# A change to a kernel

A Trainium2 kernel in raw Bass. Each change is traced through the code before it is run; then its result is given, and at the end why.

## The inputs

From the reference program:

~~~python
kernel_name = 'mk_sandwich_d1_jaxref_r4_9d045a'
~~~

The reference program's inputs, by name, type and shape:

~~~text
L0_attn_x: float32 [8, 1024, 256]
L0_attn_W_in: float32 [1024, 256]
L0_attn_conv_w: float32 [512, 1, 4]
L0_attn_conv_b: float32 [512]
L0_attn_Wx: float32 [96, 512]
L0_attn_Wdt: float32 [512, 64]
L0_attn_b_dt: float32 [512]
L0_attn_A_log: float32 [512, 16]
L0_attn_Dp: float32 [512]
L0_attn_conv_w_b: float32 [512, 1, 4]
L0_attn_conv_b_b: float32 [512]
L0_attn_Wx_b: float32 [96, 512]
L0_attn_Wdt_b: float32 [512, 64]
L0_attn_b_dt_b: float32 [512]
L0_attn_A_log_b: float32 [512, 16]
L0_attn_Dp_b: float32 [512]
L0_attn_W_out: float32 [256, 512]
L0_ffn_router_w: float32 [256, 8]
L0_ffn_router_b: float32 [8]
L0_ffn_sw1: float32 [256, 512]
L0_ffn_sb1: float32 [512]
L0_ffn_sw2: float32 [512, 256]
L0_ffn_sb2: float32 [256]
L0_ffn_rw1: float32 [8, 256, 512]
L0_ffn_rb1: float32 [8, 512]
L0_ffn_rw2: float32 [8, 512, 256]
L0_ffn_rb2: float32 [8, 256]
~~~

## The kernel

This version passes the check below. Parts that the changes do not touch are left out, as marked.

~~~python
from collections import defaultdict
from contextlib import ExitStack
import concourse.bass as bass
from concourse import mybir
F32 = mybir.dt.float32
ALU = mybir.AluOpType
ACT = mybir.ActivationFunctionType
AX_X = mybir.AxisListType.X
P = 128
BANK = 512
TAPS = 4
EPS = 1e-5
DMA_RING_BYTES = 1024
N_DECAY = 3
N_DRIVE = 3
N_B_ROW = 2
N_H_T = 3
N_SIDE = 5
N_EW = 3
CHAN_CONV_W, CHAN_CONV_B, CHAN_B_DT, CHAN_D, CHAN_A = 0, 4, 5, 6, 7
class Plan:
    def __init__(self):
        self.slots = defaultdict(list)
        self.at = {}
    def put(self, engine, slot, piece, *index):
        self.slots[engine, slot].append((piece, index))
    def close(self, first, end):
        self.first, self.end = first, end
        for (engine, slot) in self.slots:
            assert first <= slot < end, (engine, slot)
        count = defaultdict(int)
        for engine in ("pe", "dve", "act", "pool", "sp"):
            for slot in range(first, end):
                for piece, index in self.slots[engine, slot]:
                    count[piece] += 1
                    assert (piece, index) not in self.at, (piece, index)
                    self.at[piece, index] = count[piece]
    def nth(self, piece, *index):
        return self.at[piece, index]
    def of(self, engine, slot):
        return self.slots[engine, slot]
    def spread(self, steps, start, end):
        total = sum(cost for cost, _ in steps)
        spent = 0.0
        for cost, pieces in steps:
            slot = start + int(spent * (end - start) / total)
            for lag, engine, piece, *index in pieces:
                self.put(engine, slot + lag, piece, *index)
            spent += cost
class Waiter:
    def __init__(self, engine):
        self.e = engine
        self.known = {}
    def wait_ge(self, sem, value):
        if value > self.known.get(id(sem), 0):
            self.e.wait_ge(sem, value)
            self.known[id(sem)] = value
def norm_steps(kind, index, tiles):
    steps = [(0.7, [(0, "dve", "ln_stats", kind, index, j)]) for j in range(tiles // 2)]
    steps.append((0.7, [(0, "dve", "ln_var", kind, index), (0, "pool", "ln_rstd", kind, index)]))
    steps.append((0.7, []))
    steps += [(0.7, [(0, "dve", "ln_apply", kind, index, j)]) for j in range(tiles // 2)]
    return steps
# ... lines 64 to 103 left out
def mix_steps(b, EC, NH, HC, TB, DC, NX, QB, NB):
# ... lines 105 to 107 left out
    for s in range(NH):
# ... lines 109 to 115 left out
        for c in range(EC):
            j = s * EC + c
            pieces = [(0, "pe", "y_turn", b, s, c), (1, "dve", "y_add", b, s, c), (1, "pool", "gate", b, s, c)]
            if j + 2 < NH * EC:
                pieces.append((1, "sp", "dx_half_load", b, j + 2))
# ... lines 121 to 125 left out
    steps += [(0.7, []), (0.7, [])]
    steps += norm_steps("post", b, TB)
    steps += [(0.7, [(0, "dve", "res_add", b, j)]) for j in range(TB // 2)]
    steps.append((0.3, [(0, "sp", "x1_store", b)]))
    steps += norm_steps("pre", b, TB)
    for c in range(DC):
        for s in range(NH):
            steps.append((0.7, [(0, "pe", "xn2_turn", b, c, s), (1, "act", "xn2_copy", b, c, s)]))
    steps += [(0.7, [])]
    routing = [(1.5, [(0, "pe", "router_mm", b)]),
               (0.5, [(0, "dve", "peak", b), (0, "act", "probs", b)]), (0.7, []),
               (0.5, [(0, "dve", "top1", b)]), (0.5, [(0, "dve", "top2", b)])]
    for q in range(TB // QB):
        routing.append((0.7, [(0, "pe", "mix_turn", b, q), (1, "act", "mix_copy", b, q)]))
    experts = []
    for x in range(NX):
        for g in range(NH):
            for m in range(HC):
                pieces = [(0, "pe", "h1_mm", b, x, g, m), (1, "act", "h1_bias", b, x, g, m)]
                if g == 0 and m == 0:
                    pieces = [(0, "sp", "ew_load", 2 * (b * NX + x) + 1)] + pieces
                if g == NH - 1 and m == HC - 1:
                    pieces.append((1, "sp", "ew_load", 2 * (b * NX + x) + 2))
                if m == HC - 1:
                    pieces.append((1, "act", "gelu", b, x, g))
                experts.append((2.0, pieces))
        for g in range(NH):
            for q in range(QB):
                experts.append((2.0, [(2, "pe", "eo_mm", b, x, g, q), (3, "dve", "eo_add", b, x, g, q)]))
    while routing or experts:
        if routing:
            steps.append(routing.pop(0))
# ... lines 158 to 165 left out
def mamba_moe(nc, x, w_in_t, chan, wx_t, wdt_t, w_out_t, router_w, router_b, w1, b1_t, w2, b2, out):
    NB, L, D = x.shape
    ED = w_out_t.shape[0]
    DTR = wdt_t.shape[1]
    NP = wx_t.shape[2]
    N = (NP - DTR) // 2
    NX = w1.shape[0]
    E = router_w.shape[1]
    H = w1.shape[2]
    NCH = chan.shape[1] // 2
    DC, EC, HC, TB, NH = D // P, ED // P, H // P, L // P, L // BANK
    QB = BANK // P
    assert ED == BANK and H == BANK and L % BANK == 0 and D % P == 0
    PAD = TAPS
    XZW = L + 2 * PAD
    UNITS = N * EC
    NW = 2 * NB
    NU = NW * UNITS
    TILES = N * TB
    plan = Plan()
    slot = 0
    head = prepare_steps(0, EC, NH, DC)
    first = -2 * len(head) - 40
    for i, (_, pieces) in enumerate(head):
        for lag, engine, piece, *index in pieces:
            plan.put(engine, first + 2 * i + lag, piece, *index)
    for w in range(NW):
        for c in range(EC):
            u = 2 * (w * UNITS + c)
            for s in range(NH):
                plan.put("pe", u - 12, "dt_mm", w, c, s)
                plan.put("act", u - 10, "dt_bias", w, c, s)
            plan.put("act", u - 8, "softplus", w, c)
            plan.put("dve", u - 6, "delta", w, c)
            plan.put("pool", u - 6, "u_mul", w, c)
        for n in range(N):
            gn = w * N + n
            plan.put("sp", max(2 * EC * (gn - 1) - 4, -10) if gn else -10, "b_row_load", gn)
        if w + 1 < NW:
            begin = 2 * (w * UNITS + (6 if w % 2 else 2))
            plan.spread(prepare_steps(w + 1, EC, NH, DC), begin, 2 * ((w + 1) * UNITS - 8) - 18)
    for b in range(NB):
        for j in range(TB):
            plan.put("sp", 2 * EC + ((2 * b + 1) * N + N - 1) * TB + j, "y_dump", b, j)
    plan.put("sp", first, "ew_load", 0)
    for b in range(NB - 1):
        begin = 2 * (2 * (b + 1) * UNITS + EC)
        plan.spread(mix_steps(b, EC, NH, HC, TB, DC, NX, QB, NB), begin, begin + 4 * UNITS - 24)
    tail = mix_steps(NB - 1, EC, NH, HC, TB, DC, NX, QB, NB)
    for i, (_, pieces) in enumerate(tail):
# ... lines 216 to 218 left out
    nth = plan.nth
# ... lines 220 to 234 left out
    ctx = ExitStack()
    with ctx:
        def sb(name, shape):
            return ctx.enter_context(nc.sbuf_tensor(name, shape, F32))
        def sem(name):
            return ctx.enter_context(nc.semaphore(name))
        w_in_sb = sb("w_in_sb", [P, DC, 2 * ED])
        wx_sb = sb("wx_sb", [P, 2, EC, NP])
        wdt_sb = sb("wdt_sb", [DTR, 2, ED])
        w_out_sb = sb("w_out_sb", [P, EC, D])
        chan_sb = sb("chan_sb", [P, EC, 2 * NCH])
# ... lines 246 to 250 left out
        b2_sb = sb("b2_sb", [NX, D])
        rank = sb("rank", [P, TB, E])
        minus_half = sb("minus_half", [P, TB])
        expert_w = sb("expert_w", [P, N_EW, DC * H])
        xu = sb("xu", [P, 2, EC, L])
        delta = sb("delta", [P, EC, L])
        h = sb("h", [P, 2, EC, L])
        b_row = sb("b_row", [P, N_B_ROW, L])
        drive = sb("drive", [P, N_DRIVE, L])
        decay = sb("decay", [P, N_DECAY, L])
        y = sb("y", [P, TB, ED])
        xn_t = sb("xn_t", [P, DC, L])
        dbc = sb("dbc", [NP, L])
        c_col = sb("c_col", [P, 2, TB, N])
        xn2_t = sb("xn2_t", [P, DC, L])
        acc = sb("acc", [P, TB, D])
        work = sb("work", [P, 2 * HC * BANK + L])
        prep_work = sb("prep_work", [P, L + XZW])
        norm_scratch = [(sb(f"stats{i}", [P, TB, 6]), sb(f"mv{i}", [P, TB, 2]), sb(f"rstd{i}", [P, TB]))
# ... lines 270 to 273 left out
        cand = sb("cand", [P, TB, E])
        peak = sb("peak", [P, TB])
        mix = sb("mix", [P, TB, NX])
        half = HC * BANK
        prep_half = prep_work[:, 0:L]
        prep_tokens = prep_half.rearrange("p (b d) -> p b d", d=D)
        xz_pad = prep_work[:, L:L + XZW]
        dx_buf = [prep_half, xz_pad[:, PAD:PAD + L]]
        tokens = work[:, 0:TB * D].rearrange("p (b d) -> p b d", b=TB)
        z_half = work[:, 0:half].rearrange("p (c t) -> p c t", c=EC)
        y_half = work[:, half:2 * half].rearrange("p (q e) -> p q e", q=QB)
        dx_half = work[:, 2 * half:2 * half + 2 * BANK].rearrange("p (k t) -> p k t", k=2)
        h1 = work[:, 0:2 * half].rearrange("p (g m t) -> p g m t", g=2, m=HC)
        mix_t = work[0:NX, 2 * half:2 * half + L]
        h_t = [ctx.enter_context(nc.psum_tensor(f"h_t{i}", [P, ED], F32)) for i in range(N_H_T)]
        side = [ctx.enter_context(nc.psum_tensor(f"side{i}", [P, BANK], F32)) for i in range(N_SIDE)]
        b_dram = nc.dram_tensor("b_dram", [2, N, L], F32, kind="Internal").ap()
        xn_dram = nc.dram_tensor("xn_dram", [2, P, DC * L], F32, kind="Internal").ap()
        xz_dram = nc.dram_tensor("xz_dram", [EC, P, L], F32, kind="Internal").ap()
        dx_dram = nc.dram_tensor("dx_dram", [2, EC, P, L], F32, kind="Internal").ap()
        y_dram = nc.dram_tensor("y_dram", [L, ED], F32, kind="Internal").ap()
        x1_dram = nc.dram_tensor("x1_dram", [P, TB * D], F32, kind="Internal").ap()
        done = {piece: sem("s_" + piece) for piece in sorted({p for p, _ in plan.at})
                if piece not in ("b_row_load", "y_dump", "ew_load", "dx_half_load", "dx_load", "dx_store")}
        const_in = sem("const_in")
        pool_set = sem("pool_set")
        ident_set = sem("ident_set")
        neg_a_set = sem("neg_a_set")
        decay_made = sem("decay_made")
        drive_made = sem("drive_made")
        scanned = sem("scanned")
        turned = sem("turned")
        summed = sem("summed")
        soft_step = sem("soft_step")
        var_step = sem("var_step")
        route_step = sem("route_step")
        b_row_in = [sem(f"b_row_in{i}") for i in range(N_B_ROW)]
        y_dumped = [sem(f"y_dumped{i}") for i in range(TB)]
        ew_in = [sem(f"ew_in{i}") for i in range(N_EW)]
        dx_half_in = [sem(f"dx_half_in{i}") for i in range(2)]
        dx_in = [sem(f"dx_in{i}") for i in range(2)]
        dx_out = [sem(f"dx_out{i}") for i in range(2)]
        N_CONST = 11
        consts_there = 16 * N_CONST
        def chan_col(d, c, k):
            return chan_sb[:, c, d * NCH + k:d * NCH + k + 1]
        def norm_io(kind, index):
            if kind == "prep":
                return prep_tokens, prep_tokens, norm_scratch[0]
            return acc, (tokens if kind == "pre" else acc), norm_scratch[1]
        def norm_last(kind, index):
            return nth("ln_apply", kind, index, 1 if kind == "prep" else TB // 2 - 1)
        def pe_program(pe):
            def free_bank(piece, index):
                if (piece, index) in bank_before:
                    reader, its = bank_before[piece, index]
                    pe.wait_ge(done[reader], nth(reader, *its))
                return side[bank_of[piece, index]]
            def turn_tile(i):
                gn, tb = divmod(i, TB)
                pe.wait_ge(ident_set, 2)
                pe.wait_ge(scanned, (gn + 1) * EC)
                if i >= N_H_T:
                    pe.wait_ge(summed, i - N_H_T + 1)
                for c in range(EC):
                    t = pe.e.transpose(h_t[i % N_H_T][:, c * P:(c + 1) * P],
                                       h[:, gn % 2, c, tb * P:(tb + 1) * P], ident[:, :])
                t.then_inc(turned, 1)
            def side_piece(piece, index):
                bank = free_bank(piece, index)
                if piece == "xn_turn":
                    b, s, c = index
                    pe.wait_ge(ident_set, 2)
# ... lines 347 to 419 left out
                elif piece == "eo_mm":
# ... lines 421 to 426 left out
                    for m in range(HC):
                        mm = pe.e.matmul(bank[:, 0:D], h1[:, g, m, q * P:(q + 1) * P], wo[:, m, :],
                                         start=(m == 0), stop=(m == HC - 1 and not with_bias))
                    if with_bias:
                        tb = g * QB + q
                        pe.wait_ge(done["mix_copy"], nth("mix_copy", b, TB // QB - 1))
                        mm = pe.e.matmul(bank[:, 0:D], mix_t[:, tb * P:(tb + 1) * P], b2_sb[:, :],
                                         start=False, stop=True)
                mm.then_inc(done[piece], 1)
            for s in range(plan.first, plan.end):
                i = s - (2 * EC - 2)
                if 0 <= i < NW * TILES:
                    turn_tile(i)
                for piece, index in plan.of("pe", s):
                    side_piece(piece, index)
        def dve_program(dve):
            def scan_unit(k):
                gn, c = divmod(k, EC)
                o, a, v = h[:, gn % 2, c, :], decay[:, k % N_DECAY, :], drive[:, k % N_DRIVE, :]
                if (gn // N) % 2:
                    o, a, v = h[:, gn % 2, c, ::-1], decay[:, k % N_DECAY, ::-1], drive[:, k % N_DRIVE, ::-1]
                dve.wait_ge(decay_made, k + 1)
                dve.wait_ge(drive_made, k + 1)
                if gn >= 2:
                    dve.wait_ge(turned, (gn - 1) * TB)
                dve.e.tensor_tensor_scan(o, a, v, 0.0, ALU.mult, ALU.add).then_inc(scanned, 1)
            def sum_tile(i):
                gn, tb = divmod(i, TB)
                w, n = divmod(gn, N)
                b, d = divmod(w, 2)
                c_n = c_col[:, w % 2, tb, n:n + 1]
                dve.wait_ge(turned, i + 1)
                dve.wait_ge(done["c_copy"], nth("c_copy", w, NH - 1))
                if d == 0 and n == 0:
                    if b:
                        dve.wait_ge(y_dumped[tb], 16 * b)
                    dve.e.tensor_scalar(y[:, tb, :], h_t[i % N_H_T][:, :], c_n, None, ALU.mult).then_inc(summed, 1)
                else:
                    dve.wait_ge(summed, i - TB + 1)
                    dve.e.scalar_tensor_tensor(out=y[:, tb, :], in0=h_t[i % N_H_T][:, :], scalar=c_n,
                                               in1=y[:, tb, :], op0=ALU.mult, op1=ALU.add).then_inc(summed, 1)
            def wide():
                return peak[:, :].rearrange("p (b a) -> p b a", a=1).to_broadcast([P, TB, E])
            steps = [0]
            def ordered(instruction):
                steps[0] += 1
                instruction.then_inc(route_step, 1)
                dve.wait_ge(route_step, steps[0])
            def first_of_largest(p, sel):
                ordered(dve.e.tensor_reduce(peak[:, :], p, AX_X, ALU.max))
                ordered(dve.e.tensor_tensor(cand[:, :, :], p, wide(), ALU.is_equal))
                ordered(dve.e.tensor_tensor(cand[:, :, :], cand[:, :, :], rank[:, :, :], ALU.mult))
                ordered(dve.e.tensor_reduce(peak[:, :], cand[:, :, :], AX_X, ALU.max))
                ordered(dve.e.tensor_tensor(sel, cand[:, :, :], wide(), ALU.is_equal))
            def side_piece(piece, index):
                if piece == "delta":
                    w, c = index
                    dve.wait_ge(done["softplus"], nth("softplus", w, c))
                    op = dve.e.scalar_tensor_tensor(out=delta[:, c, :], in0=delta[:, c, :], scalar=0.0,
                                                    in1=dx_buf[c % 2], op0=ALU.max, op1=ALU.add)
                elif piece == "ln_stats":
                    kind, at, j = index
                    src, dst, (stats, mv, rstd) = norm_io(kind, at)
                    if kind == "prep":
                        dve.wait_ge(done["tok_load"], 16 * nth("tok_load", *at))
                    elif kind == "post":
                        dve.wait_ge(done["out_copy"], nth("out_copy", at, TB - 1))
                    elif kind == "pre":
                        dve.wait_ge(done["res_add"], nth("res_add", at, TB // 2 - 1))
                    else:
                        dve.wait_ge(done["eo_add"], nth("eo_add", at, NX - 1, NH - 1, QB - 1))
                    for tb in (2 * j, 2 * j + 1):
                        op = dve.e.bn_stats(stats[:, tb, :], src[:, tb, :])
                elif piece == "ln_var":
                    kind, at = index
                    src, dst, (stats, mv, rstd) = norm_io(kind, at)
                    n = src.shape[1]
                    dve.wait_ge(done["ln_stats"], nth("ln_stats", kind, at, n // 2 - 1))
                    for tb in range(n):
                        op = dve.e.bn_aggr(mv[:, tb, :], stats[:, tb, :])
                    op.then_inc(var_step, 1)
                    dve.wait_ge(var_step, nth("ln_var", kind, at))
                    op = dve.e.tensor_scalar(rstd[:, 0:n], mv[:, 0:n, 1], EPS, None, ALU.add)
                elif piece == "ln_apply":
                    kind, at, j = index
                    src, dst, (stats, mv, rstd) = norm_io(kind, at)
                    dve.wait_ge(done["ln_rstd"], nth("ln_rstd", kind, at))
                    for tb in (2 * j, 2 * j + 1):
                        op = dve.e.tensor_scalar(dst[:, tb, :], src[:, tb, :], mv[:, tb, 0:1], rstd[:, tb:tb + 1],
# ... lines 516 to 545 left out
                elif piece == "peak":
                    b, = index
                    bank = side[bank_of["router_mm", index]]
                    dve.wait_ge(done["router_mm"], nth("router_mm", b))
                    ordered(dve.e.tensor_tensor(
                        logits[:, :, :], bank[:, 0:TB * E].rearrange("p (b e) -> p b e", b=TB),
# ... lines 552 to 554 left out
                elif piece == "top1":
                    b, = index
                    dve.wait_ge(done["probs"], nth("probs", b))
                    ordered(dve.e.tensor_reduce(peak[:, :], logits[:, :, :], AX_X, ALU.add))
                    ordered(dve.e.reciprocal(peak[:, :], peak[:, :]))
# ... lines 560 to 570 left out
                elif piece == "eo_add":
# ... lines 572 to 575 left out
                    if xp == 0:
                        dve.wait_ge(done["top2"], nth("top2", b))
                        dve.wait_ge(done["x1_store"], 16 * nth("x1_store", b))
                        op = dve.e.tensor_scalar(acc[:, tb, :], bank[:, 0:D], mix[:, tb, 0:1], None, ALU.mult)
                    else:
                        dve.wait_ge(done["eo_add"], nth("eo_add", b, xp - 1, g, q))
                        op = dve.e.scalar_tensor_tensor(out=acc[:, tb, :], in0=bank[:, 0:D],
                                                        scalar=mix[:, tb, xp:xp + 1], in1=acc[:, tb, :],
                                                        op0=ALU.mult, op1=ALU.add)
                elif piece == "fin_add":
                    b, j = index
                    dve.wait_ge(done["ln_apply"], norm_last("fin", b))
                    dve.wait_ge(done["x1_load"], 16 * nth("x1_load", b))
                    op = dve.e.tensor_tensor(acc[:, 2 * j:2 * j + 2, :], acc[:, 2 * j:2 * j + 2, :],
                                             tokens[:, 2 * j:2 * j + 2, :], ALU.add)
                op.then_inc(done[piece], 1)
            dve.wait_ge(const_in, consts_there)
            for s in range(plan.first, plan.end):
                k, odd = divmod(s, 2)
                if not odd and 0 <= k < NU:
                    scan_unit(k)
                i = s - 2 * EC
                if 0 <= i < NW * TILES:
                    sum_tile(i)
                for piece, index in plan.of("dve", s):
                    side_piece(piece, index)
        def act_program(act):
            def feed_decay(k):
                gn, c = divmod(k, EC)
                w, n = divmod(gn, N)
                act.wait_ge(neg_a_set, 3)
                act.wait_ge(done["delta"], nth("delta", w, c))
                if k >= N_DECAY:
                    act.wait_ge(scanned, k - N_DECAY + 1)
                act.e.activation(decay[:, k % N_DECAY, :], delta[:, c, :], ACT.Exp,
                                 scale=neg_a[:, c, w % 2, n:n + 1]).then_inc(decay_made, 1)
            def side_piece(piece, index):
                if piece == "xn_copy":
                    b, s, c = index
                    act.wait_ge(done["xn_turn"], nth("xn_turn", b, s, c))
                    if b >= 2:
                        act.wait_ge(done["z_mm"], nth("z_mm", b - 2, NH - 1, EC - 1))
                    op = act.e.copy(xn_t[:, c, s * BANK:(s + 1) * BANK], side[bank_of["xn_turn", index]][:, :])
                elif piece == "xz_copy":
                    b, c, s = index
                    act.wait_ge(done["proj"], nth("proj", b, c, s))
# ... lines 622 to 624 left out
                    elif b:
                        act.wait_ge(done["delta"], nth("delta", 2 * b - 1, EC - 1))
                    op = act.e.copy(xz_pad[:, PAD + s * BANK:PAD + (s + 1) * BANK], side[bank_of["proj", index]][:, :])
                elif piece == "tap0":
                    w, c = index
                    b, d = divmod(w, 2)
                    at = PAD + (TAPS - 1) * (1 if d else -1)
                    act.wait_ge(const_in, consts_there)
# ... lines 633 to 637 left out
                    if w >= 2:
                        act.wait_ge(drive_made, (w - 1) * UNITS)
                    op = act.e.activation(xu[:, d, c, :], xz_pad[:, at:at + L], ACT.Identity,
                                          scale=chan_col(d, c, CHAN_CONV_W), bias=chan_col(d, c, CHAN_CONV_B))
# ... lines 642 to 646 left out
                elif piece == "dbc_copy":
                    w, s = index
                    act.wait_ge(done["dbc_mm"], nth("dbc_mm", w, s))
                    if w:
                        act.wait_ge(done["dt_mm"], nth("dt_mm", w - 1, EC - 1, NH - 1))
                        act.wait_ge(done["b_store"], 16 * nth("b_store", w - 1))
                        act.wait_ge(done["c_turn"], nth("c_turn", w - 1, NH - 1))
                    op = act.e.copy(dbc[:, s * BANK:(s + 1) * BANK], side[bank_of["dbc_mm", index]][0:NP, :])
                elif piece == "dx_mul":
# ... lines 656 to 658 left out
                    act.wait_ge(done["xn_turn"], nth("xn_turn", b, NH - 1, DC - 1))
                    act.wait_ge(done["xz_store"], 16 * nth("xz_store", b, EC - 1))
                    if c >= 2:
                        act.wait_ge(dx_out[c % 2], 16 * (w * (EC // 2) + c // 2))
                    op = act.e.mul(dx_buf[c % 2], xu[:, 0, c, :], chan_col(0, c, CHAN_D))
                elif piece == "c_copy":
                    w, s = index
                    act.wait_ge(done["c_turn"], nth("c_turn", w, s))
                    if w >= 2:
                        act.wait_ge(summed, (w - 1) * TILES)
                    op = act.e.copy(c_col[:, w % 2, s * QB:(s + 1) * QB, :],
                                    side[bank_of["c_turn", index]][:, 0:QB * NP].rearrange(
                                        "p (q k) -> p q k", q=QB)[:, :, DTR + N:NP])
                elif piece == "dt_bias":
                    w, c, s = index
                    act.wait_ge(done["dt_mm"], nth("dt_mm", w, c, s))
                    if w:
                        act.wait_ge(scanned, (w - 1) * UNITS + (N - 1) * EC + c + 1)
                    op = act.e.activation(delta[:, c, s * BANK:(s + 1) * BANK], side[bank_of["dt_mm", index]][:, :],
                                          ACT.Identity, bias=chan_col(w % 2, c, CHAN_B_DT))
                elif piece == "softplus":
                    w, c = index
                    log_part = dx_buf[c % 2]
                    act.wait_ge(done["dt_bias"], nth("dt_bias", w, c, NH - 1))
                    act.wait_ge(dx_out[c % 2], 16 * (w + 1) * (EC // 2))
                    if c >= 2:
                        act.wait_ge(done["delta"], nth("delta", w, c - 2))
                    done_before = 2 * (nth("softplus", w, c) - 1)
                    act.e.activation(log_part, delta[:, c, :], ACT.Abs).then_inc(soft_step, 1)
                    act.wait_ge(soft_step, done_before + 1)
                    act.e.activation(log_part, log_part, ACT.Exp, scale=-1.0).then_inc(soft_step, 1)
                    act.wait_ge(soft_step, done_before + 2)
                    op = act.e.activation(log_part, log_part, ACT.Ln, bias=1.0)
# ... lines 692 to 716 left out
                elif piece == "probs":
                    b, = index
                    act.wait_ge(done["peak"], nth("peak", b))
                    op = act.e.activation(logits[:, :, :], logits[:, :, :], ACT.Exp)
                elif piece == "mix_copy":
# ... lines 722 to 741 left out
            act.e.preload_act_table_set("natural_log_exp_and_others")
            act.wait_ge(const_in, consts_there)
            for d in range(2):
                k = d * NCH + CHAN_A
                act.e.activation(neg_a[:, :, d, :], chan_sb[:, :, k:k + N], ACT.Exp).then_inc(neg_a_set, 1)
            act.wait_ge(neg_a_set, 2)
            act.e.mul(neg_a[:, :, :, :], neg_a[:, :, :, :], -1.0).then_inc(neg_a_set, 1)
            for s in range(plan.first, plan.end):
                k, odd = divmod(s, 2)
                if not odd and 0 <= k + 2 < NU:
                    feed_decay(k + 2)
                for piece, index in plan.of("act", s):
                    side_piece(piece, index)
        def pool_program(pool):
            def feed_drive(k):
                gn, c = divmod(k, EC)
                w, n = divmod(gn, N)
                pool.wait_ge(done["u_mul"], nth("u_mul", w, c))
                pool.wait_ge(b_row_in[gn % N_B_ROW], 16 * (gn // N_B_ROW + 1))
                if k >= N_DRIVE:
                    pool.wait_ge(scanned, k - N_DRIVE + 1)
                pool.e.tensor_tensor(drive[:, k % N_DRIVE, :], xu[:, w % 2, c, :], b_row[:, gn % N_B_ROW, :],
                                     ALU.mult).then_inc(drive_made, 1)
            def side_piece(piece, index):
                if piece == "u_mul":
                    w, c = index
                    d = w % 2
                    pool.wait_ge(done["delta"], nth("delta", w, c))
                    pool.wait_ge(done["silu_x"], nth("silu_x", w))
                    pool.wait_ge(done["dbc_mm"], nth("dbc_mm", w, NH - 1))
                    if d:
                        pool.wait_ge(done["dx_add"], nth("dx_add", w, c))
                    else:
                        pool.wait_ge(done["dx_mul"], nth("dx_mul", w, c))
                    op = pool.e.tensor_tensor(xu[:, d, c, :], xu[:, d, c, :], delta[:, c, :], ALU.mult)
                elif piece == "ln_rstd":
                    kind, at = index
                    src, dst, (stats, mv, rstd) = norm_io(kind, at)
                    n = src.shape[1]
                    pool.wait_ge(done["ln_var"], nth("ln_var", kind, at))
                    op = pool.e.tensor_tensor(rstd[:, 0:n], rstd[:, 0:n], minus_half[:, 0:n], ALU.pow)
                elif piece == "gate":
                    b, s, c = index
                    j = s * EC + c
                    pool.wait_ge(done["y_add"], nth("y_add", b, s, c))
                    pool.wait_ge(done["z_silu"], nth("z_silu", b, s))
                    op = pool.e.tensor_tensor(z_half[:, c, :], z_half[:, c, :], dx_half[:, j % 2, :], ALU.mult)
                op.then_inc(done[piece], 1)
            pool.e.memset(ident[:, :], 0.0).then_inc(ident_set, 1)
            pool.wait_ge(ident_set, 1)
            pool.e.affine_select(out=ident[:, :], in_=ident[:, :], compare_op=ALU.not_equal, fill=1.0, base=0,
                                 pattern=[[-1, P]], channel_multiplier=1).then_inc(ident_set, 1)
            pool.e.memset(minus_half[:, :], -0.5).then_inc(pool_set, 1)
            for e in range(E):
                pool.e.memset(rank[:, :, e:e + 1], float(E - e)).then_inc(pool_set, 1)
            pool.e.memset(mix[:, :, E:NX], 1.0).then_inc(pool_set, 1)
            pool.e.memset(xz_pad[:, 0:PAD], 0.0).then_inc(pool_set, 1)
            pool.e.memset(xz_pad[:, PAD + L:XZW], 0.0).then_inc(pool_set, 1)
            pool.wait_ge(pool_set, 2 + E + 2)
            for s in range(plan.first, plan.end):
                k, odd = divmod(s, 2)
                if not odd and 0 <= k + 2 < NU:
                    feed_drive(k + 2)
                for piece, index in plan.of("pool", s):
                    side_piece(piece, index)
        def sp_program(sp):
            def load_const(dst, src):
                sp.e.dma_start(dst, src).then_inc(const_in, 16)
            def transfer(piece, index):
                if piece == "tok_load":
                    b, s = index
                    if s:
                        sp.wait_ge(done["xn_turn"], nth("xn_turn", b, 0, DC - 1))
                    elif b:
                        sp.wait_ge(done["delta"], nth("delta", 2 * b - 1, EC - 1))
                    sp.e.dma_start(prep_tokens[:, :, :], x[b, s * BANK:(s + 1) * BANK, :].rearrange(
                        "(b p) d -> p b d", p=P)).then_inc(done["tok_load"], 16)
# ... lines 819 to 824 left out
                elif piece == "xn_load":
                    b, = index
                    last = b == NB - 1
                    sp.wait_ge(done["proj"], nth("proj", NB - 1 if last else b + 1, EC - 1, NH - 1))
                    sp.wait_ge(done["xn_store"], 16 * nth("xn_store", NB - 1 if last else b + 1))
                    if last:
                        sp.wait_ge(done["z_mm"], nth("z_mm", b - 1, NH - 1, EC - 1))
# ... lines 832 to 838 left out
                elif piece == "xz_load":
# ... lines 840 to 843 left out
                    else:
                        sp.wait_ge(done["delta"], nth("delta", 2 * b, EC - 1))
                    sp.e.dma_start(xz_pad[:, PAD:PAD + L], xz_dram[c]).then_inc(done["xz_load"], 16)
                elif piece == "dx_load":
# ... lines 848 to 870 left out
                elif piece == "b_row_load":
                    gn, = index
                    w, n = divmod(gn, N)
                    sp.wait_ge(done["b_store"], 16 * nth("b_store", w))
                    if gn >= N_B_ROW:
                        sp.wait_ge(drive_made, (gn - N_B_ROW + 1) * EC)
                    sp.e.dma_start(b_row[:, gn % N_B_ROW, :], b_dram[w % 2, n:n + 1, :].to_broadcast([P, L])
                                   ).then_inc(b_row_in[gn % N_B_ROW], 16)
                elif piece == "y_dump":
                    b, tb = index
                    sp.wait_ge(summed, (2 * b + 1) * TILES + (N - 1) * TB + tb + 1)
                    if b:
                        sp.wait_ge(done["y_load"], 16 * nth("y_load", b - 1, tb // QB))
                    sp.e.dma_start(y_dram[tb * P:(tb + 1) * P, :], y[:, tb, :]).then_inc(y_dumped[tb], 16)
                elif piece == "y_load":
                    b, s = index
                    for q in range(QB):
                        sp.wait_ge(y_dumped[s * QB + q], 16 * (b + 1))
                    if s:
                        sp.wait_ge(done["y_turn"], nth("y_turn", b, 0, EC - 1))
# ... lines 891 to 894 left out
                elif piece == "dx_half_load":
                    b, j = index
                    s, c = divmod(j, EC)
                    sp.wait_ge(dx_out[c % 2], 16 * ((2 * b + 1) * (EC // 2) + c // 2 + 1))
                    if j >= 2:
# ... lines 900 to 953 left out
            sp.wait_ge(done["xz_store"], 16 * NB * EC)
            sp.wait_ge(done["b_store"], 16 * NW)
            for k in range(2):
                sp.wait_ge(dx_out[k], 16 * NW * (EC // 2))
            for tb in range(TB):
                sp.wait_ge(y_dumped[tb], 16 * NB)
        pe_program(Waiter(nc.tensor))
        dve_program(Waiter(nc.vector))
# ... lines 962 to 964 left out
def kernel(**inputs):
# ... lines 966 to 969 left out
    def chan(s):
        cols = [a["L0_attn_conv_w" + s][:, 0, :], a["L0_attn_conv_b" + s][:, None], a["L0_attn_b_dt" + s][:, None],
                a["L0_attn_Dp" + s][:, None], a["L0_attn_A_log" + s]]
        return np.concatenate(cols, axis=1)
# ... lines 974 to 990 left out
    args = [nc.dram_tensor(k, v.shape, mybir.dt.from_np(v.dtype), kind="ExternalInput").ap() for k, v in arrays.items()]
    out = nc.dram_tensor("out", a["L0_attn_x"].shape, F32, kind="ExternalOutput").ap()
# ... lines 993 to 996 left out
~~~

## The check

Each version is built for the chip and then run in the instruction-level simulator with its race detector on. The run must end, and the outputs must be finite and agree with the reference within bounds. A version can fail by a data race, a semaphore race, a deadlock, NaN or inf, wrong values, a read of memory that it has not written, or a refusal by the build. The simulator fills memory that was never written with NaN and refuses most reads of bytes that still belong to an earlier tile. The race detector takes semaphore waits and drains, with what follows from them, as order. Queue order serves between TensorE's matmuls and transposes, except in the row-tile case below; on another engine it does not order a compute instruction's write after an earlier compute instruction's read, whatever the distance. It also counts as data races, when nothing orders them, two engines on one PSUM bank and 32-partition quadrant, reads included; two matmuls from different row tiles of one tiling mode into one bank and quadrant; and two Pool instructions in which different Q7 cores both read or both write the same 16 partitions, the cores being counted from each operand's start partition. A wait on an engine's compute instruction covers its earlier compute instructions. Most reads of SBUF or PSUM bytes last written under another tensor's name are refused, padding included.

## Change 1, to the kernel above

~~~diff
--- before.py
+++ after.py
@@ -11,12 +11,14 @@
 TAPS = 4
 EPS = 1e-5
 DMA_RING_BYTES = 1024
-N_DECAY = 3
+N_DECAY = 2
 N_DRIVE = 3
 N_B_ROW = 2
-N_H_T = 3
-N_SIDE = 5
+N_H_T = 2
+N_SIDE = 2
 N_EW = 3
+N_SCALED = 3
+POOL_TILES = (1, 4, 6)
 CHAN_CONV_W, CHAN_CONV_B, CHAN_B_DT, CHAN_D, CHAN_A = 0, 4, 5, 6, 7
 class Plan:
     def __init__(self):
@@ -132,8 +134,8 @@
         for s in range(NH):
             steps.append((0.7, [(0, "pe", "xn2_turn", b, c, s), (1, "act", "xn2_copy", b, c, s)]))
     steps += [(0.7, [])]
-    routing = [(1.5, [(0, "pe", "router_mm", b)]),
-               (0.5, [(0, "dve", "peak", b), (0, "act", "probs", b)]), (0.7, []),
+    routing = [(1.5, [(0, "pe", "router_mm", b), (1, "dve", "peak", b), (1, "act", "probs", b)]),
+               (0.7, []),
                (0.5, [(0, "dve", "top1", b)]), (0.5, [(0, "dve", "top2", b)])]
     for q in range(TB // QB):
         routing.append((0.7, [(0, "pe", "mix_turn", b, q), (1, "act", "mix_copy", b, q)]))
@@ -193,8 +195,8 @@
         for c in range(EC):
             u = 2 * (w * UNITS + c)
             for s in range(NH):
-                plan.put("pe", u - 12, "dt_mm", w, c, s)
-                plan.put("act", u - 10, "dt_bias", w, c, s)
+                plan.put("pe", u - 14 + 2 * s, "dt_mm", w, c, s)
+                plan.put("act", u - 13 + 2 * s, "dt_bias", w, c, s)
             plan.put("act", u - 8, "softplus", w, c)
             plan.put("dve", u - 6, "delta", w, c)
             plan.put("pool", u - 6, "u_mul", w, c)
@@ -257,7 +259,7 @@
         h = sb("h", [P, 2, EC, L])
         b_row = sb("b_row", [P, N_B_ROW, L])
         drive = sb("drive", [P, N_DRIVE, L])
-        decay = sb("decay", [P, N_DECAY, L])
+        scaled = sb("scaled", [P, N_SCALED, ED])
         y = sb("y", [P, TB, ED])
         xn_t = sb("xn_t", [P, DC, L])
         dbc = sb("dbc", [NP, L])
@@ -285,6 +287,7 @@
         dx_half = work[:, 2 * half:2 * half + 2 * BANK].rearrange("p (k t) -> p k t", k=2)
         h1 = work[:, 0:2 * half].rearrange("p (g m t) -> p g m t", g=2, m=HC)
         mix_t = work[0:NX, 2 * half:2 * half + L]
+        decay = [ctx.enter_context(nc.psum_tensor(f"decay{i}", [P, L], F32)) for i in range(N_DECAY)]
         h_t = [ctx.enter_context(nc.psum_tensor(f"h_t{i}", [P, ED], F32)) for i in range(N_H_T)]
         side = [ctx.enter_context(nc.psum_tensor(f"side{i}", [P, BANK], F32)) for i in range(N_SIDE)]
         b_dram = nc.dram_tensor("b_dram", [2, N, L], F32, kind="Internal").ap()
@@ -307,6 +310,8 @@
         soft_step = sem("soft_step")
         var_step = sem("var_step")
         route_step = sem("route_step")
+        tile_scaled = sem("tile_scaled")
+        gathered = sem("gathered")
         b_row_in = [sem(f"b_row_in{i}") for i in range(N_B_ROW)]
         y_dumped = [sem(f"y_dumped{i}") for i in range(TB)]
         ew_in = [sem(f"ew_in{i}") for i in range(N_EW)]
@@ -317,6 +322,17 @@
         consts_there = 16 * N_CONST
         def chan_col(d, c, k):
             return chan_sb[:, c, d * NCH + k:d * NCH + k + 1]
+        def by_pool(i):
+            return i % TB in POOL_TILES
+        def summed_to(i):
+            rounds, tb = divmod(i + 1, TB)
+            return rounds * (TB - len(POOL_TILES)) + tb - sum(t < tb for t in POOL_TILES)
+        def pooled_to(i):
+            return i + 1 - summed_to(i)
+        def gathered_to(i):
+            first_rounds, into = divmod(i, 2 * TILES)
+            started = sum(t <= into for t in POOL_TILES)
+            return pooled_to(i) - first_rounds * len(POOL_TILES) - started
         def norm_io(kind, index):
             if kind == "prep":
                 return prep_tokens, prep_tokens, norm_scratch[0]
@@ -334,7 +350,10 @@
                 pe.wait_ge(ident_set, 2)
                 pe.wait_ge(scanned, (gn + 1) * EC)
                 if i >= N_H_T:
-                    pe.wait_ge(summed, i - N_H_T + 1)
+                    if by_pool(i - N_H_T):
+                        pe.wait_ge(tile_scaled, pooled_to(i - N_H_T))
+                    else:
+                        pe.wait_ge(summed, summed_to(i - N_H_T))
                 for c in range(EC):
                     t = pe.e.transpose(h_t[i % N_H_T][:, c * P:(c + 1) * P],
                                        h[:, gn % 2, c, tb * P:(tb + 1) * P], ident[:, :])
@@ -434,7 +453,7 @@
                                          start=False, stop=True)
                 mm.then_inc(done[piece], 1)
             for s in range(plan.first, plan.end):
-                i = s - (2 * EC - 2)
+                i = s - (2 * EC - 1)
                 if 0 <= i < NW * TILES:
                     turn_tile(i)
                 for piece, index in plan.of("pe", s):
@@ -442,9 +461,9 @@
         def dve_program(dve):
             def scan_unit(k):
                 gn, c = divmod(k, EC)
-                o, a, v = h[:, gn % 2, c, :], decay[:, k % N_DECAY, :], drive[:, k % N_DRIVE, :]
+                o, a, v = h[:, gn % 2, c, :], decay[k % N_DECAY][:, :], drive[:, k % N_DRIVE, :]
                 if (gn // N) % 2:
-                    o, a, v = h[:, gn % 2, c, ::-1], decay[:, k % N_DECAY, ::-1], drive[:, k % N_DRIVE, ::-1]
+                    o, a, v = h[:, gn % 2, c, ::-1], decay[k % N_DECAY][:, ::-1], drive[:, k % N_DRIVE, ::-1]
                 dve.wait_ge(decay_made, k + 1)
                 dve.wait_ge(drive_made, k + 1)
                 if gn >= 2:
@@ -462,7 +481,7 @@
                         dve.wait_ge(y_dumped[tb], 16 * b)
                     dve.e.tensor_scalar(y[:, tb, :], h_t[i % N_H_T][:, :], c_n, None, ALU.mult).then_inc(summed, 1)
                 else:
-                    dve.wait_ge(summed, i - TB + 1)
+                    dve.wait_ge(summed, summed_to(i - TB))
                     dve.e.scalar_tensor_tensor(out=y[:, tb, :], in0=h_t[i % N_H_T][:, :], scalar=c_n,
                                                in1=y[:, tb, :], op0=ALU.mult, op1=ALU.add).then_inc(summed, 1)
             def wide():
@@ -595,7 +614,7 @@
                 if not odd and 0 <= k < NU:
                     scan_unit(k)
                 i = s - 2 * EC
-                if 0 <= i < NW * TILES:
+                if 0 <= i < NW * TILES and not by_pool(i):
                     sum_tile(i)
                 for piece, index in plan.of("dve", s):
                     side_piece(piece, index)
@@ -607,8 +626,24 @@
                 act.wait_ge(done["delta"], nth("delta", w, c))
                 if k >= N_DECAY:
                     act.wait_ge(scanned, k - N_DECAY + 1)
-                act.e.activation(decay[:, k % N_DECAY, :], delta[:, c, :], ACT.Exp,
+                act.e.activation(decay[k % N_DECAY][:, :], delta[:, c, :], ACT.Exp,
                                  scale=neg_a[:, c, w % 2, n:n + 1]).then_inc(decay_made, 1)
+            def scale_tile(i):
+                gn, tb = divmod(i, TB)
+                w, n = divmod(gn, N)
+                b, d = divmod(w, 2)
+                at = gathered_to(i) - 1
+                act.wait_ge(turned, i + 1)
+                act.wait_ge(done["c_copy"], nth("c_copy", w, NH - 1))
+                if d == 0 and n == 0:
+                    if b:
+                        act.wait_ge(y_dumped[tb], 16 * b)
+                    into = y[:, tb, :]
+                else:
+                    if at >= N_SCALED:
+                        act.wait_ge(gathered, at - N_SCALED + 1)
+                    into = scaled[:, at % N_SCALED, :]
+                act.e.mul(into, h_t[i % N_H_T][:, :], c_col[:, w % 2, tb, n:n + 1]).then_inc(tile_scaled, 1)
             def side_piece(piece, index):
                 if piece == "xn_copy":
                     b, s, c = index
@@ -665,7 +700,8 @@
                     w, s = index
                     act.wait_ge(done["c_turn"], nth("c_turn", w, s))
                     if w >= 2:
-                        act.wait_ge(summed, (w - 1) * TILES)
+                        act.wait_ge(summed, summed_to((w - 1) * TILES - 1))
+                        act.wait_ge(tile_scaled, pooled_to((w - 1) * TILES - 1))
                     op = act.e.copy(c_col[:, w % 2, s * QB:(s + 1) * QB, :],
                                     side[bank_of["c_turn", index]][:, 0:QB * NP].rearrange(
                                         "p (q k) -> p q k", q=QB)[:, :, DTR + N:NP])
@@ -748,8 +784,11 @@
             act.e.mul(neg_a[:, :, :, :], neg_a[:, :, :, :], -1.0).then_inc(neg_a_set, 1)
             for s in range(plan.first, plan.end):
                 k, odd = divmod(s, 2)
-                if not odd and 0 <= k + 2 < NU:
-                    feed_decay(k + 2)
+                if not odd and 0 <= k + N_DECAY < NU:
+                    feed_decay(k + N_DECAY)
+                i = s - 2 * EC
+                if 0 <= i < NW * TILES and by_pool(i):
+                    scale_tile(i)
                 for piece, index in plan.of("act", s):
                     side_piece(piece, index)
         def pool_program(pool):
@@ -762,6 +801,13 @@
                     pool.wait_ge(scanned, k - N_DRIVE + 1)
                 pool.e.tensor_tensor(drive[:, k % N_DRIVE, :], xu[:, w % 2, c, :], b_row[:, gn % N_B_ROW, :],
                                      ALU.mult).then_inc(drive_made, 1)
+            def pool_tile(i):
+                tb = i % TB
+                at = gathered_to(i) - 1
+                pool.wait_ge(tile_scaled, pooled_to(i))
+                pool.wait_ge(gathered, at - len(POOL_TILES) + 1)
+                pool.e.tensor_tensor(y[:, tb, :], y[:, tb, :], scaled[:, at % N_SCALED, :], ALU.add
+                                     ).then_inc(gathered, 1)
             def side_piece(piece, index):
                 if piece == "u_mul":
                     w, c = index
@@ -802,6 +848,9 @@
                 k, odd = divmod(s, 2)
                 if not odd and 0 <= k + 2 < NU:
                     feed_drive(k + 2)
+                i = s - 2 * EC - 1
+                if 0 <= i < NW * TILES and by_pool(i) and i % (2 * TILES) >= TB:
+                    pool_tile(i)
                 for piece, index in plan.of("pool", s):
                     side_piece(piece, index)
         def sp_program(sp):
@@ -878,7 +927,11 @@
                                    ).then_inc(b_row_in[gn % N_B_ROW], 16)
                 elif piece == "y_dump":
                     b, tb = index
-                    sp.wait_ge(summed, (2 * b + 1) * TILES + (N - 1) * TB + tb + 1)
+                    i = (2 * b + 1) * TILES + (N - 1) * TB + tb
+                    if by_pool(i):
+                        sp.wait_ge(gathered, gathered_to(i))
+                    else:
+                        sp.wait_ge(summed, summed_to(i))
                     if b:
                         sp.wait_ge(done["y_load"], 16 * nth("y_load", b - 1, tb // QB))
                     sp.e.dma_start(y_dram[tb * P:(tb + 1) * P, :], y[:, tb, :]).then_inc(y_dumped[tb], 16)
~~~

### Trace

**Step 1. Hunks in order.**
- Constants: `N_DECAY` 3→2, `N_H_T` 3→2, `N_SIDE` 5→2; new `N_SCALED = 3`, `POOL_TILES = (1, 4, 6)`.
- `routing`: `peak` and `probs` move to lag 1 after `router_mm`.
- Plan: `dt_mm` moves from slot `u - 12` to `u - 14 + 2 * s`, and `dt_bias` from `u - 10` to `u - 13 + 2 * s`.
- `scaled` replaces `decay` in SBUF; `decay` becomes a list of PSUM tensors `[P, L]`.
- New semaphores `tile_scaled` and `gathered`; new counters `by_pool`, `summed_to`, `pooled_to`, `gathered_to`.
- PE: `turn_tile` waits for one of two readers, and its slot becomes `i + 2 * EC - 1`.
- DVE: the scan reads PSUM decay; the `summed` wait is recounted; pool tiles are skipped.
- ACT: `feed_decay` writes PSUM; new `scale_tile`; `c_copy` waits on both counters; the look-ahead is `k + N_DECAY`.
- Pool: new `pool_tile`, one slot after `scale_tile`.
- SP: `y_dump` waits on `gathered` or `summed`.

**Step 2. Sizes and PSUM space.** `assert ED == BANK` gives ED = 512, so EC = 4. UNITS = 4N. `POOL_TILES` reaches 6, so L = 1024 is the natural reading (TB = 8, NH = 2, TILES = 8N = 2·UNITS). Each `decay[i]` is 4 KiB per partition, two banks, so 4 + 2 + 2 = 8 banks: exactly the eight the Trainium skill gives. The scan has one PSUM input (decay) and one SBUF input (drive), so its operands are legal. ACT writes fp32 to PSUM, which is also legal.

**Step 3. Are the new counters right?** Take TB = 8.
- `summed_to(0)`: divmod(1, 8) = (0, 1), 1 − 0 = 1. `summed_to(7)` = 5. `pooled_to(7)` = 3.
- First gathered tile, i = 9: `pooled_to(9)` = 4, `started` = 3, so `gathered_to(9)` = 1 and `at` = 0.
- i = 17: `pooled_to` = 7, so `at` = 3. `scale_tile` waits `gathered >= 1`, which is the add that read slot 0 of `scaled`. The reuse is covered.
- At the next batch's i = 2·TILES + 9, the three first-round tiles of both batches are subtracted, so the count continues without a gap.

The counters hold.

**Step 4. Is y ordered between ACT and Pool?** The first-round `scale_tile` writes `y[:, tb, :]`; for b > 0 it waits `y_dumped[tb]`. `pool_tile(9)` waits `tile_scaled >= 4`, which covers ACT's earlier write for tb 1. Later adds wait `gathered >= at - 2`, the previous add on the same tb. DVE keeps the other five tiles, waiting `summed_to(i - TB)`. Each row of y has one accumulating engine, and `y_dump` waits on that engine's counter.

**Step 5. h_t with two banks.** `turn_tile(i)` waits on the reader of i − 2: `tile_scaled` at `pooled_to(i - 2)` or `summed` at `summed_to(i - 2)`. For i = 3 the reader of tile 1 is ACT, value 1; for i = 4 the reader of tile 2 is DVE, value 2. That reader sits at slot i − 2 + 8, and the turn at slot i + 7, one slot later. `turned` orders the read after the write. No bank is shared in time here.

**Step 6. decay with two buffers.** `feed_decay(k + 2)` at ACT slot 2k waits `scanned >= k + 1`, and scan k is issued at DVE slot 2k. Scan k waits `decay_made >= k + 1`, fed at ACT slot 2(k − 2). So decay k cannot exist until ACT's queue has passed every piece planned before slot 2k − 4. That figure matters for any ACT piece that waits on `scanned`.

**Step 7. Which ACT pieces wait on `scanned`?** The one in print is `dt_bias`, whose slot moved:
`act.wait_ge(scanned, (w - 1) * UNITS + (N - 1) * EC + c + 1)` when w ≥ 1.
With UNITS = N·EC, the value is w·UNITS − EC + c + 1, which is scan k = w·UNITS − 4 + c plus one. The wait protects `delta[:, c, :]` from being overwritten while the last n of window w − 1 still needs it.

Is that scan reachable when ACT stands at `dt_bias`? With u = 2(w·UNITS + c):
- scan k is at DVE slot 2k = u − 8;
- its decay is fed by `feed_decay(k)` at ACT slot 2(k − 2) = u − 12;
- the old `dt_bias` was at u − 10, after u − 12, so the decay had already been issued;
- the new `dt_bias` with s = 0 is at `u - 13`, before u − 12.

ACT therefore blocks at slot u − 13 on a scan whose decay ACT itself issues one slot later.

**Step 8. Numbers for w = 1, c = 0.** Let N = 16: UNITS = 64, u = 128. `dt_bias(1, 0, 0)` is at ACT slot 115 and waits `scanned >= 0 + 15 * 4 + 0 + 1 = 61`, that is scan 60. ACT has so far run slots up to 114: the last `feed_decay` was at slot 114, k + 2 = 59. So `decay_made` is at most 60. Scan 60 waits `decay_made >= 61`. `feed_decay(60)` belongs to slot 116, behind the blocked wait. `scanned` stops at 60 and ACT needs 61.

The result does not depend on N: the gap of one slot follows from EC = 4 and look-ahead 2. w = 1 always exists because NW = 2·NB.

**Step 9. Could the wait be dropped by `Waiter`?** It emits a wait only if the value exceeds what is known. By slot 114 the largest `scanned` wait from `feed_decay(59)` is 59 − 2 + 1 = 58, below 61. Earlier printed `dt_bias` pieces of w = 0 carry no such wait. The wait is emitted. Another engine does not increment `decay_made`; only `feed_decay` does. The circle is closed: ACT waits for DVE's scan 60, DVE waits for ACT's decay 60.

**Step 10. Remaining places.**
- `c_copy` for w ≥ 2 now waits on ACT's own `tile_scaled` through tile (w − 1)·TILES − 1, whose last pool tile sits at slot (w − 1)·TILES + 6. Its own slot comes from `prepare_steps`, left out.
- `N_SIDE = 2` depends on `bank_of` and `bank_before`, lines left out. Printed reader lags are one slot, and of PE slot s `scale_tile` at slot s + 1 needs only the turn that opens it.
- `peak` one slot after `router_mm` still waits on `done["router_mm"]`.

None of these precedes the stall in certainty.

**Step 11. Weighing.** The tile counters, scaled slots, y rows and PSUM space hold on the printed lines. Moving `dt_bias` to u − 13 puts its `scanned` wait ahead of the `feed_decay` on which that scan depends, on the same in-order ACT queue. This stalls every schedule at the end of window 0, well before an output is written. The forecast is a deadlock.

Verdict before the run: it deadlocks (chance of passing: 3 in 100).

### Result

The version deadlocked.

~~~text
DeadlockException: Deadlock detected!
simulate(): machine quiescent with 35 timeline(s) still parked — deadlock:
  core 0 I-18211: parked on SemWait { wait: SyncWait { sync_type: semaphore, id: 164, ant_name: Some("turned"), wait_mode: sem_ge_imm, wait_value: Some(112), wait_reg: None }, receive_overhead_ns: 11 }
  core 0 I-28842: parked on SemWait { wait: SyncWait { sync_type: semaphore, id: 163, ant_name: Some("scanned"), wait_mode: sem_ge_imm, wait_value: Some(61), wait_reg: None }, receive_overhead_ns: 8 }
  core 0 I-36657: parked on SemWait { wait: SyncWait { sync_type: semaphore, id: 169, ant_name: Some("tile_scaled"), wait_mode: sem_ge_imm, wait_value: Some(41), wait_reg: None }, receive_overhead_ns: 8 }
  core 0 I-41536: parked on SemWait { wait: SyncWait { sync_type: semaphore, id: 162, ant_name: Some("drive_made"), wait_mode: sem_ge_imm, wait_value: Some(64), wait_reg: None }, receive_overhead_ns: 0 }
  core 0 I-720: parked on SemWait { wait: SyncWait { sync_type: semaphore, id: 106, ant_name: Some("s_dt_bias"), wait_mode: sem_ge_imm, wait_value: Some(9), wait_reg: None }, receive_overhead_ns: 29 }
[cut]
~~~

## Trying a fix

Steps 7 and 8 name ACT's wait, `scanned` 61, at `dt_bias` in slot 115, but the message closes the circle earlier. DVE never reaches scan 60 in slot 120: it is parked in slot 119 on `turned` 112 for tile 111. PE is parked on `s_dt_bias` 9, that blocked piece, likely through side-bank reuse in slot 116, after turning tile 109. Pool lacks `tile_scaled` 41, tile 108, which ACT scales in slot 116. The moved `dt_bias` slot sets this off. Moving it only behind `feed_decay(60)` leaves PE able to block before turn 111. It must wait no earlier than its scan's slot, u - 8, with `dt_mm` one slot ahead. `softplus`, put later in that slot, still follows both halves, so nothing else moves.

~~~diff
--- before.py
+++ after.py
@@ -196,6 +196,6 @@
             u = 2 * (w * UNITS + c)
             for s in range(NH):
-                plan.put("pe", u - 14 + 2 * s, "dt_mm", w, c, s)
-                plan.put("act", u - 13 + 2 * s, "dt_bias", w, c, s)
+                plan.put("pe", u - 9, "dt_mm", w, c, s)
+                plan.put("act", u - 8, "dt_bias", w, c, s)
             plan.put("act", u - 8, "softplus", w, c)
             plan.put("dve", u - 6, "delta", w, c)
~~~

At ACT slot u - 8, `dt_bias` needs scan slot u - 8. Its decay was fed at u - 12, and the turns and tile readings before it lie in slots up to u - 9, so none sits behind the blocked wait. PE slot u - 9 issues both halves, one per side bank. The risk is the left-out `bank_of` allocation where mix pieces share that odd slot, or a later fault in the new tile path that this stall hid. Chance of passing: 72 in 100.

The patched version passed the check.

The pass confirms that `dt_bias` in slot `u - 8` removes the stall; the patched version was not run on a chip. It cures the fault and gives up the stagger of the two halves and their slots of lead over `softplus`. "It must wait no earlier than its scan's slot" is too strong: the slot argument, which rests in part on the left-out side-bank order, and the pass support `u - 8`; neither shows that every earlier slot fails. "One per side bank" guesses at the left-out `bank_of`.

## Why change 1 failed

Rule: a wait on an in-order queue may not stand ahead of work on that queue which its counter needs, directly or through other engines. ACT feeds the scans and now also reads tiles. Before the change `dt_bias` at `u - 10` followed the feed at `u - 12`, DVE read every `h_t` tile, and five side banks gave PE room. A chip would hang too (not run): the Trainium skill's "Debugging Trainium Hangs" lists unsatisfiable semaphore waits.

The trace in hindsight. The forecast of a deadlock was right. Steps 7 and 8 decided it: `dt_bias` in slot 115 stands ahead of `feed_decay(60)` in slot 116. Step 9 closes the circle at scan 60's decay, but DVE had stopped one slot earlier, on a tile. That longer circle starts at the same ACT wait, and the decay circle would still have closed without it. N = 16 in step 8 was an assumption; the wait value 61 settles it. Step 10 left `bank_of` and the `c_copy` slot open; the patched version passed with both unchanged, which speaks for them in this check only.

To carry over. When a piece that waits on a consumer's counter is moved earlier on an in-order queue, compare its new slot with the slots where the same queue issues what that consumer needs, directly or through other engines; here one slot was enough to close a circle.
